# A change to a kernel

A Trainium2 kernel in raw Bass. Each change is traced through the code before it is run; then its result is given, and at the end why.

## The inputs

From the reference program:

~~~python
kernel_name = 'mk_seq_preln_d1_jaxref_r8_d3a063'
~~~

The reference program's inputs, by name, type and shape:

~~~text
L0_attn_hidden_states: float32 [16, 256, 128]
L0_attn_attn_norm_w: float32 [128]
L0_attn_Wq: float32 [128, 64]
L0_attn_Wk: float32 [128, 64]
L0_attn_Wv: float32 [128, 128]
L0_attn_Wg: float32 [128, 128]
L0_attn_Wgk1: float32 [128, 16]
L0_attn_Wgk2: float32 [16, 64]
L0_attn_bgk2: float32 [64]
L0_attn_gnorm_w: float32 [32]
L0_attn_Wo: float32 [128, 128]
L0_attn_mlp_norm_w: float32 [128]
L0_attn_W_gate: float32 [128, 352]
L0_attn_W_up: float32 [128, 352]
L0_attn_W_down: float32 [352, 128]
L0_ffn_ew: float32 [6, 3]
L0_ffn_act_w: float32 [6]
L0_ffn_We: float32 [20, 128, 128]
L0_ffn_be: float32 [20, 128]
L0_ffn_Wq: float32 [6, 128, 128]
L0_ffn_Wk: float32 [6, 128, 128]
L0_ffn_Wv: float32 [6, 128, 128]
L0_ffn_Wo: float32 [6, 128, 128]
L0_ffn_ln_g: float32 [128]
L0_ffn_ln_b: float32 [128]
~~~

## The kernel

This version passes the check below. Parts that the changes do not touch are left out, as marked.

~~~python
from contextlib import ExitStack
import numpy as np
import concourse.bass as bass
from concourse import mybir
ALU = mybir.AluOpType
ACT = mybir.ActivationFunctionType
AX_X = mybir.AxisListType.X
F32 = mybir.dt.float32
F32R = mybir.dt.float32r
BF16 = mybir.dt.bfloat16
U32 = mybir.dt.uint32
P = 128
D = 128
BATCH, T = 16, 256
TILES = BATCH * T // P
# ... lines 16 to 23 left out
TPI = 4
TOK = TPI * P
ITERS = TILES // TPI
BPI = TOK // T
# ... lines 28 to 30 left out
KT = T // P
# ... lines 32 to 47 left out
IN, OUT = 3, 7
# ... lines 49 to 52 left out
    out, at = [], 0
# ... lines 54 to 61 left out
def mlp_bank(m, j):
    first = 4 if isinstance(j, int) and j == ITERS - 1 else 6
# ... lines 64 to 66 left out
        self.sem, self.place, self.events = sem, place, events
    def at(self, n):
        return n * self.events + self.place
# ... lines 70 to 83 left out
def build(nc, a, consts, out):
    ds = bass.ds
    with ExitStack() as ctx:
# ... lines 87 to 90 left out
        bank = [ctx.enter_context(nc.psum_tensor(f"bank{n}", [P, 512], F32)) for n in range(8)]
# ... lines 92 to 122 left out
        st = [sb(f"st{r}", [P, JH, 2 * T], F32R) for r in range(STACKS)]
        hl = [sb(f"hl{n}", [P, 4, T], F32R) for n in range(2)]
        qk = [sb(f"qk{n}", [P, 2, T])[:, :, :] for n in range(2)]
        mxp = [sb(f"mxp{n}", [P, KT, 2, MROW, JH], BF16) for n in range(2)]
        mrows = [sb(f"mrows{n}", [MCOLS, T], BF16) for n in range(2)]
        mst = [sb(f"mst{n}", [P, JH, T], BF16) for n in range(2)]
# ... lines 129 to 134 left out
            def carve(*dims, rows=P):
                n = int(np.prod(dims))
                v = region[0:rows, at[0]:at[0] + n]
                at[0] += n
                assert at[0] <= UW, at[0]
                if len(dims) == 2:
                    v = v.rearrange("p (a b) -> p a b", a=dims[0])
                elif len(dims) == 3:
                    v = v.rearrange("p (a b c) -> p a b c", a=dims[0], b=dims[1])
                return v
            return carve, at
        carve, used = carver()
# ... lines 147 to 160 left out
        am = carve(TPI, GH * P)
        kvs = carve(BPI, 3, D, rows=QK)
        osb = carve(TOK)
        sq = carve(TOK)
        later = used[0]
        uu = carve(TOK)
        x2 = carve(TPI, D)
        nn = carve(TPI, D)
        nT = carve(TOK)
        eg = carve(2, TOK)
        hid = carve(MT, TOK)
        until = used[0]
        bst = carve(TPI, 6)
        mv = carve(2, TPI)
        sm = carve(3, TPI)
        ve = carve(2, TPI)
        rr = carve(2, TPI)
        rt = carve(2, TPI)
        ss = carve(TPI)
        ve2 = carve(TPI)
        rr2 = carve(TPI)
        rt2 = carve(TPI)
        first_end = used[0]
        carve, used = carver()
        used[0] = later
        wgk1 = carve(RANK)
        wgk1T = carve(P, rows=RANK)
        wgk2 = carve(QK, rows=RANK)
        assert used[0] <= until
        wqkv_raw = xT[:, 0:3 * NODES * D].rearrange("p (j c n) -> p j c n", j=3, c=NODES)
        wo_raw = xT[:, 18 * D:24 * D].rearrange("p (c n) -> p c n", c=NODES)
        weT = xT[:, 24 * D:30 * D].rearrange("p (b n) -> p b n", b=2)
        be_rows = xT[0:EDGES, 30 * D:31 * D]
        used[0] = first_end
        we_raw = carve(EDGES, D)
        wqk = carve(2 * NODES, D).rearrange("p (j c) n -> p j c n", j=2)
        carve, used = carver()
        probT = [carve(KT * H, T) for _ in range(2)]
        raw = carve(2 * T)
# ... lines 200 to 206 stand in the diff
        fmean = carve(KT)
        fve = carve(KT)
        fr = carve(KT)
        frt = carve(3, KT)
        node = carve(LIVE, NODES - 1, T)
        used[0] = max(used[0], first_end)
        vaug = [carve(KT, H * VW) for _ in range(VALS)]
        mx = [carve(KT * 2 * JH) for _ in range(2)]
        mrest = carve(KT * 2 * JH)
        x1n = carve(TPI, D)
        st2 = carve(TPI, 6)
        mv2 = carve(2, TPI)
        sm2 = carve(3, TPI)
        ve3 = carve(TPI)
        rr3 = carve(TPI)
        rt3 = carve(TPI)
        def names(text):
            return {n: sem(n) for n in text.split()}
        def chain(name, events):
            one, events = sem(name), events.split()
            return {e: Event(one, k + 1, len(events)) for k, e in enumerate(events)}
        L = names("x_first x_half x_in const_in wa_in gk_in wo_in mlp_in cols_in nodew_in scal_in ln_in")
        S = names("wa_ok we_t we_c fold_ps fold_ok be_c "
                  "bias_w am0 eps_ok one_ok ones_ok heads_ok scaled_ok prep_d")
        A = names("xn_ok h_ok hT_ps hT_ok z_ps b_ps eb_ok qkp_ps qke_ok qbd_ok "
                  "v_ps v_ok g_ps eg_ok sg_ok keT_ps keT_ok kv_ps am_ok "
                  "n_ok nT_ps nT_ok gate_ps up_ps eg2_ok si_ok hid_ok y_ps res_ok x1_ok xn2_ok "
                  "xT_ps xT_ok t1_ok xa_ok")
        B = names("qk_ps v_ps2 qk_ok hi_ok lo_ok vals_ok s_ps max_ok mhi_ok mrest_ok mmid_ok mlo_ok mt_ps mt_ok x_ps exp_ok pv_ok "
                  "node_ok vones out_ok out_stored last_stored")
# ... lines 237 to 243 stand in the diff
        A.update(chain("outs", "o_ps o_ok"))
        A.update(chain("heads", "sq_ok ms_ps msl_ok rstd_ok u_ok at_ps x2_ok ss_ok"))
        S.update(chain("gk", "gk1_t gk1_c gk_ps"))
        S.update(chain("bias", "bias_ps bias_c bo_ps bo_ok bias_f nb_b nb_ps"))
        B.update(chain("ctx", "raw_ok rawT_ps rec_ok ctxc_ok ctxT_ps ctxT_ok node_ps"))
        a_ps = [sem(f"a_ps{t}") for t in range(TPI)]
        stacked = [sem(f"stacked{r}") for r in range(STACKS)]
        m_in = [sem(f"m_in{n}") for n in range(2)]
        x_d = a["L0_attn_hidden_states"].rearrange("b t d -> (b t) d").rearrange("(n p) d -> p n d", p=P)
        out_d = out.rearrange("b t d -> (b t) d").rearrange("(n t p) d -> n p t d", t=KT, p=P)
        def col(v):
            return v.rearrange("(d a) -> d a", a=1)
        def slots(eng, body, prepare={}):
            for n in range(-1, 3):
                body(*(m if m >= 0 else None for m in (n + 1, n, n - 1, n - 2)))
                if n in prepare:
                    prepare[n]()
            with eng.Fori(3, ITERS - 1) as n:
                body(n + 1, n, n - 1, n - 2)
            for n in range(ITERS - 1, ITERS + 2):
                body(*(m if m < ITERS else None for m in (n + 1, n, n - 1, n - 2)))
                if n in prepare:
                    prepare[n]()
        class Step:
            def __init__(self, n):
                self.n = n
                self.c, self.lb = n % (NODES * LIVE) // LIVE, n % LIVE
                self.f = n // (NODES * LIVE) * LIVE + self.lb
                self.last = self.c == NODES - 1
            def nodes(self):
                whole, rest = divmod(self.n, NODES * LIVE)
                return whole * (NODES - 1) * LIVE + min(rest + 1, (NODES - 1) * LIVE)
            def uses(self, ring):
                return self.n // ring + 1
        def at_slot(t, behind):
            return Step(t - behind) if 0 <= t - behind < STEPS else None
        def node_slots(body):
            for t in range(EARLY, STEPS + W_AT):
                body(*stages(t))
        def stages(t):
            return (t, *(at_slot(t, n) for n in (0, S_AT, M_AT, X_AT, D_AT, Z_AT, W_AT)))
        def s_bank(s, k, e):
            return bank[S_RING[(s.n * UNITS + 2 * k + e) % len(S_RING)]]
        def x_bank(x, k, e):
            return bank[X_RING[(x.n * UNITS + 2 * k + e) % len(X_RING)]]
        def unit(k):
            return k // 2, k % 2
        def update(bb, c):
            at = (bb * 2 + c // 2) * D
# ... lines 293 to 298 stand in the diff
        def final_root(eng, z):
            f = z.f
            eng.wait_ge(B["fra"].sem, B["fra"].at(f))
            eng.tensor_tensor(frt[:, 0, :], fr, fr, ALU.mult)
            eng.tensor_scalar(frt[:, 1, :], fr, 1.5, None, ALU.mult)
            eng.tensor_scalar(frt[:, 2, :], fve, -0.5, None, ALU.mult).then_inc(B["frb"].sem, 1)
            eng.wait_ge(B["frb"].sem, B["frb"].at(f))
            eng.tensor_tensor(frt[:, 0, :], frt[:, 0, :], frt[:, 2, :], ALU.mult).then_inc(B["frc"].sem, 1)
            eng.wait_ge(B["frc"].sem, B["frc"].at(f))
            eng.tensor_tensor(frt[:, 0, :], frt[:, 0, :], fr, ALU.mult).then_inc(B["frd"].sem, 1)
            eng.wait_ge(B["frd"].sem, B["frd"].at(f))
            eng.tensor_tensor(fr, frt[:, 0, :], frt[:, 1, :], ALU.add).then_inc(B["fr_ok"].sem, 1)
            eng.wait_ge(B["fr_ok"].sem, B["fr_ok"].at(f))
            eng.tensor_tensor(fmean, fmean, fr, ALU.mult).then_inc(B["fnb_ok"].sem, 1)
        def final_scale(eng, w):
            f = w.f
            tiles = xall[:, ds(f * KT, KT), :]
            eng.wait_ge(B["fyn_ok"].sem, B["fyn_ok"].at(f))
            eng.tensor_tensor(fyn, fyn, lng[:, 0:1, :].to_broadcast([P, KT, D]), ALU.mult).then_inc(B["fg_ok"].sem, 1)
            eng.wait_ge(B["fg_ok"].sem, B["fg_ok"].at(f))
            eng.tensor_tensor(fyn, fyn, lng[:, 1:2, :].to_broadcast([P, KT, D]), ALU.add).then_inc(B["fb_ok"].sem, 1)
            eng.wait_ge(B["fb_ok"].sem, B["fb_ok"].at(f))
            eng.tensor_tensor(tiles, fyn, tiles, ALU.add).then_inc(B["out_ok"], 1)
        block = ctx.enter_context(nc.Block())
        @block.sync
        def _(sp):
            sp.dma_start(cst[:, :], consts).then_inc(L["const_in"], 16)
            sp.dma_start(xall[:, 0:TPI, :], x_d[:, 0:TPI, :]).then_inc(L["x_first"], 16)
            sp.dma_start(cols[:, 0:1], col(a["L0_attn_attn_norm_w"])).then_inc(L["cols_in"], 16)
            sp.dma_start(cols[:, 1:2], col(a["L0_attn_mlp_norm_w"])).then_inc(L["cols_in"], 16)
            for h in range(GH):
                sp.dma_start(cols[DV * h:DV * h + DV, 2:3], col(a["L0_attn_gnorm_w"])).then_inc(L["cols_in"], 16)
            sp.dma_start(wa[:, 0:QK], a["L0_attn_Wq"]).then_inc(L["wa_in"], 16)
            sp.dma_start(wa[:, QK:2 * QK], a["L0_attn_Wk"]).then_inc(L["wa_in"], 16)
            sp.dma_start(wa[:, 2 * QK:2 * QK + D], a["L0_attn_Wv"]).then_inc(L["wa_in"], 16)
            sp.dma_start(wa[:, 2 * QK + D:], a["L0_attn_Wg"]).then_inc(L["wa_in"], 16)
            sp.dma_start(wo[:, :], a["L0_attn_Wo"]).then_inc(L["wo_in"], 16)
            sp.dma_start(wgu[:, 0, :], a["L0_attn_W_gate"]).then_inc(L["mlp_in"], 16)
            sp.dma_start(wgu[:, 1, :], a["L0_attn_W_up"]).then_inc(L["mlp_in"], 16)
            sp.dma_start(wd[:, 0:2, :], a["L0_attn_W_down"][0:256, :].rearrange("(m p) d -> p m d", p=P)).then_inc(L["mlp_in"], 16)
# ... lines 339 to 375 left out
            for t in range(EARLY):
                phase(*stages(t))
# ... lines 378 to 382 left out
        def _(pool):
# ... lines 384 to 411 left out
            def split(a):
# ... lines 413 to 417 left out
                pool.tensor_tensor(to[:, 0::2, :], qk[a.n % 2], one_col[:, :].unsqueeze(2).to_broadcast([P, 2, T]), ALU.mult)\
# ... lines 419 to 459 left out
            def phase(t, a, s, m, x, d, z, w):
                if m is not None:
                    split_maxima(m)
                if w is not None and w.last and w.n < STEPS - 1:
# ... lines 464 to 466 left out
                here = z is not None and z.last and z.n < STEPS - 1
# ... lines 468 to 473 left out
            for t in range(EARLY):
                phase(*stages(t))
# ... lines 476 to 478 left out
        def _(act):
# ... lines 480 to 485 left out
            def first(f, i, k, j):
                if i is not None:
                    act.wait_ge(A["qke_ok"], i + 1)
                    for h in range(GH):
                        n = act.activation(qbd[:, h, :], qe, ACT.Copy, scale=head_mask[:, h:h + 1])
# ... lines 491 to 493 left out
                if k is not None:
# ... lines 495 to 499 left out
                    if f is None and i is None:
                        phase(*stages(0))
                if f is not None:
                    inverse_root(ve, rr, f, "ve_ok", "rl", "ra")
                if isinstance(i, int) and i == 1:
                    transposed_weights()
                if j is not None:
                    gate_tanh(j, 0)
                    gate_tanh(j, 1)
                    if f is None and i is None and k is None:
                        phase(*stages(2))
                if i is not None:
                    act.wait_ge(A["g_ps"], i + 1)
                    act.activation(sg, bank[0][:, :], ACT.Tanh, scale=0.5).then_inc(A["eg_ok"], 1)
# ... lines 514 to 523 left out
                if f is None and i is None and k is not None:
                    phase(*stages(1))
# ... lines 526 to 529 left out
                if f is not None:
# ... lines 531 to 533 left out
                    act.activation(za, za, ACT.Ln, bias=1.0).then_inc(A["l_ok"].sem, 1)
# ... lines 535 to 541 left out
                if i is not None:
                    act.wait_ge(S["eps_ok"], 1)
                    act.wait_ge(A["ms_ps"].sem, A["ms_ps"].at(i))
                    act.activation(sq, bank[5][:, :], ACT.Ln, bias=eps_col[:, 0:1]).then_inc(A["msl_ok"].sem, 1)
                    act.wait_ge(A["msl_ok"].sem, A["msl_ok"].at(i))
                    act.activation(sq, sq, ACT.Exp, scale=-0.5).then_inc(A["rstd_ok"].sem, 1)
                if f is not None:
                    act.wait_ge(A["b_ps"], f + 1)
                    act.activation(eb, bank[1][:, :], ACT.Exp, scale=sign_col).then_inc(A["eb_ok"], 1)
# ... lines 551 to 554 left out
            def inverse_root(v, r, n, ready, log, done, sems=A, scale=1.0):
                act.wait_ge(sems[ready].sem, sems[ready].at(n))
                act.activation(r, v, ACT.Ln, scale=scale).then_inc(sems[log].sem, 1)
                act.wait_ge(sems[log].sem, sems[log].at(n))
                act.activation(r, r, ACT.Exp, scale=-0.5).then_inc(sems[done].sem, 1)
            def copy_qk(a):
# ... lines 561 to 564 left out
                act.activation(qk[a.n % 2][:, 0, :], bank[IN][:, 0:T], ACT.Identity, bias=bcol[:, a.c, 1:2])
                act.activation(qk[a.n % 2][:, 1, :], bank[IN][:, T:2 * T], ACT.Identity, bias=bcol[:, a.c, 0:1]).then_inc(B["qk_ok"], 1)
            def copy_xT(j, of):
                act.wait_ge(A["xT_ps"], j + 1)
                act.activation(xT[:, ds(j * TOK, TOK)], bank[of][:, :], ACT.Copy).then_inc(A["xT_ok"], 1)
            def gate_tanh(j, m):
                act.wait_ge(A["gate_ps"], j * MT + m + 1)
                if m == 2:
                    act.wait_ge(A["hid_ok"], j * MT + m - 1)
                act.activation(eg[0:MROWS[m], m % 2, :], bank[mlp_bank(m, j)][0:MROWS[m], :], ACT.Tanh, scale=0.5).then_inc(A["eg2_ok"], 1)
            def transposed_weights():
                act.wait_ge(S["we_t"], 1)
                act.activation(beT, bank[6][:, 3 * D:3 * D + EDGES], ACT.Copy).then_inc(S["be_c"], 1)
                for c in range(NODES):
                    act.wait_ge(S["we_t"], c + 1)
                    if c >= 2:
                        act.wait_ge(S["fold_ps"], c - 1)
                    act.activation(weT[:, c % 2, :], bank[6 + c % 2][:, 0:3 * D], ACT.Copy).then_inc(S["we_c"], 1)
            def exps(x, k):
                g, kt = unit(k)
                for e in range(2):
                    u = x.n * UNITS + 2 * k + e
                    act.wait_ge(B["x_ps"], u + 1)
                    if x.n > 1 and k == 0 and e == 0:
                        act.wait_ge(B["pv_ok"], x.n - 1)
                    to = probT[x.n % 2][:, kt * H:kt * H + H, :].rearrange("p (j s) q -> p j s q", s=2)[:, 2 * g:2 * g + 2, e, :]
                    act.activation(to, x_bank(x, k, e)[:, :].rearrange("p (j q) -> p j q", j=2), ACT.Exp).then_inc(B["exp_ok"], 1)
            def copy_node(z):
                act.wait_ge(B["node_ps"].sem, B["node_ps"].at(z.n))
                act.activation(node[:, z.lb, z.c, :], bank[OUT][:, T:2 * T], ACT.Identity, bias=bcol[:, z.c, 2:3])\
                    .then_inc(B["node_ok"], 1)
            def copy_vals(m):
                act.wait_ge(B["v_ps2"], m.n + 1)
                if m.n < VALS:
                    act.wait_ge(B["vones"], m.n + 1)
                v = vaug[m.n % VALS].rearrange("p k (h w) -> p k h w", w=VW)
                act.activation(v[:, :, :, 0:DH], bank[IN][:, 0:T].rearrange("p (k h d) -> p k h d", k=KT, h=H), ACT.Copy).then_inc(B["vals_ok"], 1)
            def copy_ctxT(d):
                act.wait_ge(B["ctxT_ps"].sem, B["ctxT_ps"].at(d.n))
                act.activation(ctxT, bank[OUT][:, 0:T], ACT.Copy).then_inc(B["ctxT_ok"].sem, 1)
            def final_rows(z):
                act.wait_ge(B["fnb_ok"].sem, B["fnb_ok"].at(z.f))
# ... lines 607 to 613 stand in the diff
                    copy_node(z)
                if x is not None:
                    exps(x, 0)
                if t - 2 in TAILS:
                    copy_xT(TAILS[t - 2], IN)
                if x is not None:
                    exps(x, 1)
                if t - 1 in TAILS:
                    inverse_root(ve3, rr3, TAILS[t - 1], "ve3_ok", "r3l", "r3a")
                if z is not None and z.last:
                    inverse_root(fve, fr, z.f, "fve_ok", "frl", "fra", B)
                if a is not None:
                    copy_qk(a)
                if x is not None:
                    exps(x, 2)
                if d is not None:
                    copy_ctxT(d)
                if m is not None:
                    copy_vals(m)
                if x is not None:
                    exps(x, 3)
                if z is not None and z.last:
                    final_rows(z)
            slots(act, first)
            act.preload_act_table_set(LOGS)
            node_slots(phase)
        @block.vector
        def _(dve):
            def scale_q(c):
                return scal[:, 3 * c:3 * c + 1]
            def first(f, i, k, j):
                if k is not None:
                    dve.wait_ge(A["t1_ok"], k + 1)
                    dve.wait_ge(A["rstd_ok"].sem, A["rstd_ok"].at(k))
                    dve.tensor_tensor(uu, osb, sq, ALU.mult).then_inc(A["u_ok"].sem, 1)
                if i is not None:
                    dve.wait_ge(A["eb_ok"], i + 1)
                    dve.wait_ge(A["qkp_ps"], i + 1)
                    dve.tensor_tensor(qke, bank[2][:, :], eb, ALU.mult).then_inc(A["qke_ok"], 1)
                if k is not None:
                    dve.wait_ge(A["at_ps"].sem, A["at_ps"].at(k))
                    dve.wait_ge(A["xn_ok"], k + 1)
                    if j is not None:
                        dve.wait_ge(A["res_ok"], j + 1)
                    dve.tensor_tensor(x2, quads(5), xn, ALU.add).then_inc(A["x2_ok"].sem, 1)
                if f is not None:
                    if i is None:
                        dve.wait_ge(L["x_first"], 16)
                    elif isinstance(f, int) and f < ITERS // 2:
                        dve.wait_ge(L["x_half"], 16)
                    else:
                        dve.wait_ge(L["x_in"], 16)
                    for t in range(TPI):
                        n = dve.bn_stats(bst[:, t, :], xall[:, ds(TPI * f + t, 1), :])
                    n.then_inc(A["bn1"].sem, 1)
                    moments(bst, mv, sm, f, "bn1", "sm1", "sd1", "mv1")
                    dve.wait_ge(A["mv1"].sem, A["mv1"].at(f))
                    dve.tensor_scalar(ve[:, 0, :], mv[:, 1, :], LN_EPS, None, ALU.add)
                    dve.tensor_scalar(ve[:, 1, :], mv[:, 1, :], 1.0 + RMS_EPS, RMS_EPS * LN_EPS, ALU.mult, ALU.add).then_inc(A["ve_ok"].sem, 1)
                if k is not None:
# ... lines 674 to 679 stand in the diff
                    if i is not None:
                        dve.wait_ge(A["xn_ok"], i + 1)
                    dve.tensor_tensor(xs, rr[:, 0, :], ve[:, 1, :], ALU.mult).then_inc(A["xa_ok"], 1)
                    dve.wait_ge(A["xa_ok"], f + 1)
                    dve.tensor_tensor(xs, xs, rr[:, 1, :], ALU.mult)
                    for t in range(TPI):
                        n = dve.tensor_scalar(hh[:, t, :], xall[:, ds(TPI * f + t, 1), :].squeeze(1), mv[:, 0, t:t + 1], rr[:, 1, t:t + 1],
                                              ALU.subtract, ALU.mult)
                    n.then_inc(A["h_ok"], 1)
                    if i is None:
                        scale_first()
                if isinstance(i, int) and i == 0:
                    dve.wait_ge(L["wo_in"], 16)
# ... lines 693 to 707 stand in the diff
                if i is not None:
                    dve.wait_ge(A["kv_ps"], 2 * i + 2)
                    for bb in range(BPI):
                        for c in range(3):
                            n = dve.scalar_tensor_tensor(kvs[:, bb, c, :], update(bb, c), ends(bb, c), state_mask, ALU.mult, ALU.mult)
                    n.then_inc(A["kvs_ok"].sem, 1)
                if j is not None:
                    silu_gate(j, 2)
                    times_up(j, 2)
                    if f is None and i is None and k is None:
                        maxes(stages(2)[2], 2)
                        maxes(stages(2)[2], 3)
                if i is not None:
                    for c, (got, did) in ((1, ("kvs_ok", "s2_ok")), (2, ("s2_ok", "s3_ok"))):
                        dve.wait_ge(A[got].sem, A[got].at(i))
                        for bb in range(BPI):
                            n = dve.scalar_tensor_tensor(kvs[:, bb, c, :], kvs[:, bb, c - 1, :], ends(bb, c), kvs[:, bb, c, :],
                                                         ALU.mult, ALU.add)
                        n.then_inc(A[did].sem, 1)
                    dve.wait_ge(A["eg_ok"], i + 1)
                    dve.scalar_tensor_tensor(sg, sg, 1.0, bank[0][:, :], ALU.add, ALU.mult).then_inc(A["sg_ok"], 1)
                if i is not None:
                    scores(i, 2)
                    scores(i, 3)
                if j is not None:
                    add_mlp(j)
                    if f is None and i is None:
                        return
                    x1_stats(j)
                if f is not None:
                    dve.wait_ge(A["z_ps"], f + 1)
                    zps = bank[1][:, 0:TPI * QK].rearrange("p (t k) -> p t k", t=TPI)
                    dve.tensor_tensor(zb, zps, bgk[:, :].unsqueeze(1).to_broadcast([P, TPI, QK]), ALU.add).then_inc(A["zb_ok"].sem, 1)
                    dve.wait_ge(A["zb_ok"].sem, A["zb_ok"].at(f))
                    dve.scalar_tensor_tensor(za, zb, -1.0, zb, ALU.mult, ALU.min).then_inc(A["za_ok"].sem, 1)
                if j is not None:
                    x1_moments(j)
                if f is not None:
                    dve.wait_ge(A["l_ok"].sem, A["l_ok"].at(f))
# ... lines 747 to 761 left out
            def newton(eng, v, r, t, n, first, second, third, done, A=A):
                eng.wait_ge(A[first].sem, A[first].at(n))
                eng.tensor_tensor(t, r, r, ALU.mult).then_inc(A[second].sem, 1)
                eng.wait_ge(A[second].sem, A[second].at(n))
                eng.scalar_tensor_tensor(t, t, -0.5, v, ALU.mult, ALU.mult).then_inc(A[third].sem, 1)
                eng.wait_ge(A[third].sem, A[third].at(n))
                eng.scalar_tensor_tensor(r, t, 1.5, r, ALU.add, ALU.mult).then_inc(A[done].sem, 1)
            def ends(bb, c):
                at = bb * T + (c + 1) * CHUNK - 1
# ... lines 771 to 776 left out
            def x1_stats(j):
                dve.wait_ge(L["x_in"], 16)
                dve.wait_ge(A["x1_ok"], j + 1)
                for t in range(TPI):
                    n = dve.bn_stats(st2[:, t, :], xall[:, ds(TPI * j + t, 1), :])
# ... lines 782 to 793 left out
            def silu_gate(j, m):
                n = MROWS[m]
                dve.wait_ge(A["eg2_ok"], j * MT + m + 1)
                dve.scalar_tensor_tensor(eg[0:n, m % 2, :], eg[0:n, m % 2, :], 1.0, bank[mlp_bank(m, j)][0:n, :], ALU.add, ALU.mult)\
                    .then_inc(A["si_ok"], 1)
# ... lines 799 to 803 left out
            def scores(i, t):
                dve.wait_ge(S["am0"], 1)
                dve.wait_ge(a_ps[t], i + 1)
                dve.copy_predicated(am[:, t, :], causal, bank[[4, 2][t % 2]][:, :]).then_inc(A["am_ok"], 1)
# ... lines 808 to 814 left out
            def scale_weights():
                dve.wait_ge(L["mlp_in"], 64)
                dve.tensor_scalar(wgu[:, 0, :], wgu[:, 0, :], cols[:, 1:2], None, ALU.mult)
                dve.tensor_scalar(wgu[:, 1, :], wgu[:, 1, :], cols[:, 1:2], 0.5, ALU.mult, ALU.mult)
                dve.wait_ge(L["scal_in"], 32)
                for c in range(NODES):
                    dve.wait_ge(S["fold_ps"], c + 1)
                    src = bank[3 + c % 2]
                    dve.tensor_scalar(w_fold[:, c, 0, :], src[:, 0:D], scale_q(c), float(DH) ** -0.5, ALU.mult, ALU.mult)
                    for j in range(1, 3):
                        k = dve.tensor_scalar(w_fold[:, c, j, :], src[:, j * D:(j + 1) * D], scal[:, 3 * c + j:3 * c + j + 1], None, ALU.mult)
                    k.then_inc(S["fold_ok"], 1)
# ... lines 827 to 840 left out
                dve.tensor_tensor(bcol[:, :, 2:3], bank[7][:, 64:64 + NODES].unsqueeze(2), scal[:, 18:24].unsqueeze(2), ALU.mult)\
                    .then_inc(S["bo_ok"].sem, 1)
                dve.wait_ge(S["bo_ok"].sem, S["bo_ok"].at(0))
                dve.wait_ge(S["bias_w"], 1)
                dve.tensor_tensor(bcol[:, :, 2:3], bcol[:, :, 2:3], bprod[:, :, 3:4], ALU.add).then_inc(S["bias_f"].sem, 1)
                dve.wait_ge(S["bias_f"].sem, S["bias_f"].at(0))
                dve.tensor_copy(nb5w, bcol[:, NODES - 1, 2:3].to_broadcast([P, D])).then_inc(S["nb_b"].sem, 1)
            def last_bias():
                dve.wait_ge(S["nb_ps"].sem, S["nb_ps"].at(0))
                dve.tensor_copy(nb5[:, :], bank[6][:, 256:256 + D]).then_inc(S["prep_d"], 1)
            def maxes(s, k):
                qt, g = unit(k)
                for e in range(2):
                    dve.wait_ge(B["s_ps"], s.n * UNITS + 2 * k + e + 1)
                    old = at_slot(s.n, 2)
                    if old is not None and k == 0 and e == 0:
                        dve.wait_ge(B["mlo_ok"], old.n + 1)
                    to = (qt * 2 + e) * JH + 2 * g
                    dve.tensor_reduce(mx[s.n % 2][:, to:to + 2], s_bank(s, k, e)[:, :].rearrange("p (j k) -> p j k", j=2), AX_X, ALU.max,
                                      negate=True).then_inc(B["max_ok"], 1)
            def copy_raw(d):
                dve.wait_ge(B["pv_ok"], d.n + 1)
                if d.n > 0:
                    dve.wait_ge(B["rawT_ps"].sem, B["rawT_ps"].at(d.n - 1))
                dve.tensor_copy(raw, bank[OUT][:, :]).then_inc(B["raw_ok"].sem, 1)
            def copy_rows(m):
                dve.wait_ge(B["mt_ps"], m.n + 1)
                old = at_slot(m.n, 2)
                if old is not None:
                    dve.wait_ge(m_in[old.n % 2], 32 * old.uses(2))
                dve.tensor_copy(mrows[m.n % 2][:, :], bank[IN][0:MCOLS, 0:P].bitcast(BF16)).then_inc(B["mt_ok"], 1)
            def normalise(d):
                dve.wait_ge(B["rawT_ps"].sem, B["rawT_ps"].at(d.n))
                t = bank[OUT][:, :].rearrange("p (a w) -> p a w", w=VW)
                dve.reciprocal(rec, t[:, :, DH]).then_inc(B["rec_ok"].sem, 1)
                if d.n > 0:
                    dve.wait_ge(B["ctxT_ps"].sem, B["ctxT_ps"].at(d.n - 1))
                dve.wait_ge(B["rec_ok"].sem, B["rec_ok"].at(d.n))
                dve.tensor_tensor(ctxc.rearrange("p t (h d) -> p (t h) d", h=H), t[:, :, 0:DH],
# ... lines 880 to 902 stand in the diff
                if w is not None and w.n == STEPS - 1:
                    dve.wait_ge(L["ln_in"], 32)
                    final_scale(dve, w)
                if m is not None:
                    copy_rows(m)
                if d is not None:
                    copy_raw(d)
                if s is not None:
                    maxes(s, 1)
                if d is not None:
                    normalise(d)
                if s is not None:
                    maxes(s, 2)
                    maxes(s, 3)
                if t in TAILS:
                    x1_stats(TAILS[t])
                    x1_moments(TAILS[t])
                if t - 1 in TAILS:
                    x1_norm(TAILS[t - 1])
            slots(dve, first, {1: biases, 2: last_bias})
            node_slots(phase)
        @block.tensor
        def _(pe):
            def mm(o, w, x, start=True, stop=True, skip=False):
                return pe.matmul(o, w, x, start=start, stop=stop, skip_group_check=skip)
            pe.wait_ge(L["const_in"], 16)
            pe.wait_ge(L["gk_in"], 48)
            pe.transpose(bank[6][0:RANK, 0:P], wgk1, ident).then_inc(S["gk1_t"].sem, 1)
            pe.wait_ge(S["gk1_c"].sem, S["gk1_c"].at(0))
            mm(bank[6][:, 128:128 + QK], wgk1T, wgk2).then_inc(S["gk_ps"].sem, 1)
            def first(f, i, k, j):
                if j is not None:
                    pe.wait_ge(A["nT_ok"], j + 1)
                    gate(j, 0)
                if k is not None:
                    pe.wait_ge(A["u_ok"].sem, A["u_ok"].at(k))
                    for t in range(TPI):
                        n = mm(bank[5][:, t * P:(t + 1) * P], uu[:, t * P:(t + 1) * P], wo[:, :])
                    n.then_inc(A["at_ps"].sem, 1)
                    if f is None and i is None:
                        project_qk(stages(0)[1])
                if i is not None:
                    pe.wait_ge(A["qke_ok"], i + 1)
                    mm(bank[0][:, :], wa[:, 2 * QK + D:], hT).then_inc(A["g_ps"], 1)
                    for t in range(TPI):
                        n = pe.transpose(bank[2][:, t * QK:(t + 1) * QK], ke[:, t * P:(t + 1) * P], ident[QK:2 * QK, QK:2 * QK])
                    n.then_inc(A["keT_ps"], 1)
                if j is not None:
                    if not (isinstance(j, int) and j in (0, ITERS - 1)):
                        pe.wait_ge(A["xT_ok"], j)
                    gate(j, 1)
                if isinstance(i, int) and i == 1:
                    fold_weights()
                if i is not None:
                    pe.wait_ge(L["const_in"], 16)
                    pe.wait_ge(A["keT_ok"], i + 1)
                    pe.wait_ge(A["v_ok"], i + 1)
                    for odd in range(2):
                        r = CHUNK * odd
                        for bb in range(BPI):
                            for c in range(odd, 3, 2):
                                t = bb * KT + c // 2
                                n = mm(update(bb, c), keT[r:r + CHUNK, t, :], vsb[r:r + CHUNK, t, :])
                        n.then_inc(A["kv_ps"], 1)
                    pe.wait_ge(A["qbd_ok"], i + 1)
                    for t in range(2):
# ... lines 969 to 974 stand in the diff
                        scores(stages(2)[2], 1)
                        project_qk(stages(2)[1])
                    for m in range(2):
                        pe.wait_ge(A["si_ok"], j * MT + m + 1)
                        up(j, m)
                    pe.wait_ge(A["hid_ok"], j * MT + 1)
                    gate(j, 2)
                    pe.wait_ge(A["hid_ok"], j * MT + 2)
                    up(j, 2)
# ... lines 984 to 993 stand in the diff
                        pe.wait_ge(A["nT_ok"], k + 1)
                    for t in range(TPI):
                        n = pe.transpose(bank[5][:, t * P:(t + 1) * P], hh[:, t, :], ident)
                    n.then_inc(A["hT_ps"], 1)
                if j is not None:
                    if f is None and i is None and k is None:
                        scores(stages(2)[2], 2)
                        scores(stages(2)[2], 3)
                    mlp_out(j)
                    if f is None and i is None:
                        return
                if f is not None:
                    pe.wait_ge(A["hT_ok"], f + 1)
                    if i is not None:
                        pe.wait_ge(A["kvs_ok"].sem, A["kvs_ok"].at(i))
                    if i is None:
                        pe.wait_ge(S["wa_ok"], 1)
                    for t in range(TPI):
                        n = mm(bank[1][:, t * QK:(t + 1) * QK], hT[:, t * P:(t + 1) * P], wz[:, :])
                    n.then_inc(A["z_ps"], 1)
                if i is not None:
                    pe.wait_ge(A["sg_ok"], i + 1)
                    pe.wait_ge(A["s3_ok"].sem, A["s3_ok"].at(i))
                    for t in range(TPI):
                        pe.wait_ge(A["am_ok"], TPI * i + t + 1)
                        for h in range(GH):
                            mm(bank[0][DV * h:DV * h + DV, t * P:(t + 1) * P], vsb[:, t, DV * h:DV * h + DV],
                               am[:, t, h * P:(h + 1) * P], stop=False, skip=True)
                        for cc in range(2):
                            c = 2 * (t % KT) + cc
                            if c > 0:
                                at = t * P + cc * CHUNK
                                n = mm(bank[0][:, at:at + CHUNK], kvs[:, t // KT, c - 1, :], qe[:, at:at + CHUNK],
                                       start=False, skip=True)
                    n.then_inc(A["o_ps"].sem, 1)
                if f is not None:
                    mm(bank[2][:, :], wa[:, 0:2 * QK], hT).then_inc(A["qkp_ps"], 1)
                    for t in range(TPI):
                        n = mm(bank[4][:, t * P:(t + 1) * P], hT[:, t * P:(t + 1) * P], wa[:, 2 * QK:2 * QK + D])
# ... lines 1033 to 1062 left out
            def source(s, n):
                return xT[:, s.f * T:s.f * T + T] if n < 0 else node[:, s.lb, n, :]
            def project_qk(a):
# ... lines 1066 to 1069 left out
                if a.c == 0:
                    pe.wait_ge(A["xT_ok"], a.f * T // TOK + 1)
# ... lines 1072 to 1077 left out
                mm(bank[IN][:, 0:T], w_fold[:, a.c, 1, :], source(a, g[1]))
                mm(bank[IN][:, T:2 * T], w_fold[:, a.c, 0, :], source(a, g[0])).then_inc(B["qk_ps"], 1)
# ... lines 1080 to 1088 left out
            def heads_scores(i, t):
                mm(bank[[4, 2][t % 2]][:, :].rearrange("p (h c) -> p h c", h=GH), ke[:, t * P:(t + 1) * P],
                   qbd[:, :, t * P:(t + 1) * P]).then_inc(a_ps[t], 1)
# ... lines 1092 to 1132 left out
            def scores(s, k):
                qt, g = unit(k)
                r = s.n % STACKS
                if k == 0:
                    pe.wait_ge(stacked[r], 96 * s.uses(STACKS))
                for e in range(2):
                    before = s.n * UNITS + 2 * k + e - len(S_RING)
                    if before >= 0:
                        pe.wait_ge(B["max_ok"], before + 1)
                for n in range(2):
                    for e in range(2):
                        rows, j = slice(HALF * e, HALF * e + KROWS), 2 * g + n
                        i = mm(s_bank(s, k, e)[:, n * T:n * T + T], st[r][rows, j, T + qt * P:T + qt * P + P], st[r][rows, j, 0:T])
                        if n == 1:
                            i.then_inc(B["s_ps"], 1)
            def weights(x, k):
# ... lines 1149 to 1160 left out
                for n in range(2):
                    for e in range(2):
                        rows, j = slice(HALF * e, HALF * e + KROWS), 2 * g + n
                        i = mm(x_bank(x, k, e)[:, n * T:n * T + T], st[r][rows, j, kt * P:kt * P + P], st[r][rows, j, T:2 * T],
# ... lines 1165 to 1177 left out
            def pv(d):
                pe.wait_ge(B["exp_ok"], d.n * UNITS + UNITS)
                pe.wait_ge(B["vals_ok"], d.n + 1)
                if d.n > 0:
                    old = Step(d.n - 1)
                    if old.last:
                        pe.wait_ge(B["fin_read"].sem, B["fin_read"].at(old.f))
                    else:
                        pe.wait_ge(B["node_ok"], old.nodes())
                for g in range(2):
                    for kt in range(KT):
                        for j in range(GCOL):
                            h = g * GCOL + j
                            k = mm(bank[OUT][32 * j:32 * j + 32, g * T:(g + 1) * T], vaug[d.n % VALS][:, kt, VW * h:VW * h + VW],
                                   probT[d.n % 2][:, kt * H + h, :], start=(kt == 0), stop=(kt == KT - 1), skip=True)
                k.then_inc(B["pv_ok"], 1)
            def transpose_raw(d):
                pe.wait_ge(B["raw_ok"].sem, B["raw_ok"].at(d.n))
                for qt in range(KT):
                    for g in range(2):
                        to = (qt * 2 + g) * P
                        k = pe.transpose(bank[OUT][:, to:to + P], raw[:, g * T + qt * P:g * T + (qt + 1) * P], ident)
                k.then_inc(B["rawT_ps"].sem, 1)
            def transpose_ctx(d):
                pe.wait_ge(B["ctxc_ok"].sem, B["ctxc_ok"].at(d.n))
                for qt in range(KT):
                    k = pe.transpose(bank[OUT][:, qt * P:(qt + 1) * P], ctxc[:, qt, :], ident)
                k.then_inc(B["ctxT_ps"].sem, 1)
            def project(d):
                to, prev = bank[OUT], source(d, GRAPH[d.c]["src"][0])
                pe.wait_ge(B["ctxT_ok"].sem, B["ctxT_ok"].at(d.n))
                if not d.last:
                    mm(to[:, T:2 * T], w_res[:, d.c, :], prev, stop=False)
                    mm(to[:, T:2 * T], w_out[:, d.c, :], ctxT, start=False).then_inc(B["node_ps"].sem, 1)
                else:
                    for t in range(KT):
                        r, o = slice(t * P, (t + 1) * P), slice(T + t * P, T + (t + 1) * P)
# ... lines 1215 to 1217 left out
            def phase(t, a, s, m, x, d, z, w):
                def burst(k):
                    if s is not None:
                        scores(s, k)
# ... lines 1222 to 1253 left out
def kernel(**inputs):
# ... lines 1255 to 1264 left out
    out = nc.dram_tensor("out_0", (BATCH, T, D), F32, kind="ExternalOutput").ap()
# ... lines 1266 to 1268 left out
~~~

## The check

Each version is built for the chip and then run in the instruction-level simulator with its race detector on. The run must end, and the outputs must be finite and agree with the reference within bounds. A version can fail by a data race, a semaphore race, a deadlock, NaN or inf, wrong values, a read of memory that it has not written, or a refusal by the build. The simulator fills memory that was never written with NaN and refuses most reads of bytes that still belong to an earlier tile.

## Change 1, to the kernel above

~~~diff
--- before.py
+++ after.py
@@ -200,7 +200,7 @@
         rec = carve(KT * H)
         ctxc = carve(KT, D)
         ctxT = carve(T)
-        fy = carve(KT, D)
+        fy = [carve(KT, D) for _ in range(2)]
         fyn = carve(KT, D)
         fst = carve(KT, 6)
         fag = carve(KT, 2)
@@ -237,7 +237,8 @@
         A.update(chain("ln1", "bn1 sm1 sd1 mv1 ve_ok rl ra rb rc rstd1_ok"))
         A.update(chain("rms2", "ve2_ok r2l r2a r2b r2c rstd2_ok"))
         A.update(chain("ln2", "bn2 sm2 sd2 mv2 ve3_ok r3l r3a r3b r3c rstd3_ok"))
-        B.update(chain("fin", "fin_read fbn fag_ok fve_ok frl fra frb frc frd fr_ok fnb_ok fyn_ok"))
+        B.update(chain("fsum", "fin_read fbn fag_ok"))
+        B.update(chain("fin", "fve_ok frl fra frb frc frd fr_ok fnb_ok fyn_ok"))
         B.update(chain("fout", "fg_ok fb_ok"))
         A.update(chain("logsig", "zb_ok za_ok e_ok l_ok gl_ok"))
         A.update(chain("state", "kvs_ok s2_ok s3_ok"))
@@ -293,6 +294,8 @@
             return bank[[3, 1][c % 2]][0:QK, at:at + D]
         def final_norm(eng, z):
             f = z.f
+            if f > 0:
+                eng.wait_ge(B["fyn_ok"].sem, B["fyn_ok"].at(f - 1))
             eng.wait_ge(B["fag_ok"].sem, B["fag_ok"].at(f))
             eng.tensor_scalar(fmean, fag[:, :, 0], -1.0, None, ALU.mult)
             eng.tensor_scalar(fve, fag[:, :, 1], 1.0, FFN_LN_EPS, ALU.mult, ALU.add).then_inc(B["fve_ok"].sem, 1)
@@ -607,7 +610,7 @@
                 if z.f > 0:
                     act.wait_ge(B["out_ok"], z.f)
                 for t in range(KT):
-                    n = act.activation(fyn[:, t, :], fy[:, t, :], ACT.Identity, scale=fr[:, t:t + 1], bias=fmean[:, t:t + 1])
+                    n = act.activation(fyn[:, t, :], fy[z.f % 2][:, t, :], ACT.Identity, scale=fr[:, t:t + 1], bias=fmean[:, t:t + 1])
                 n.then_inc(B["fyn_ok"].sem, 1)
             def phase(t, a, s, m, x, d, z, w):
                 if z is not None and not z.last:
@@ -674,6 +677,15 @@
                     dve.wait_ge(A["ss_ok"].sem, A["ss_ok"].at(k))
                     dve.tensor_scalar(ve2, ss, 1.0 / D, RMS_EPS, ALU.mult, ALU.add).then_inc(A["ve2_ok"].sem, 1)
                     newton(dve, ve2, rr2, rt2, k, "r2a", "r2b", "r2c", "rstd2_ok")
+                if i is not None:
+                    scores(i, 0)
+                    scores(i, 1)
+                if j is not None:
+                    silu_gate(j, 0)
+                    silu_gate(j, 1)
+                    if f is None and i is None and k is None:
+                        maxes(stages(2)[2], 0)
+                        maxes(stages(2)[2], 1)
                 if f is not None:
                     newton(dve, ve, rr, rt, f, "ra", "rb", "rc", "rstd1_ok")
                     dve.wait_ge(A["rstd1_ok"].sem, A["rstd1_ok"].at(f))
@@ -693,15 +705,6 @@
                     dve.tensor_scalar(wo[:, :], wo[:, :], cols[:, 2:3], 0.5, ALU.mult, ALU.mult)
                 if isinstance(i, int) and i == 1:
                     scale_weights()
-                if j is not None:
-                    silu_gate(j, 0)
-                    silu_gate(j, 1)
-                    if f is None and i is None and k is None:
-                        maxes(stages(2)[2], 0)
-                        maxes(stages(2)[2], 1)
-                if i is not None:
-                    scores(i, 0)
-                    scores(i, 1)
                 if j is not None:
                     times_up(j, 0)
                     times_up(j, 1)
@@ -880,23 +883,28 @@
                                   rec.unsqueeze(2).to_broadcast([P, KT * H, DH]), ALU.mult).then_inc(B["ctxc_ok"].sem, 1)
             def final_sum(z):
                 dve.wait_ge(B["node_ps"].sem, B["node_ps"].at(z.n))
-                if z.f > 0:
-                    dve.wait_ge(B["fyn_ok"].sem, B["fyn_ok"].at(z.f - 1))
-                dve.tensor_tensor(fy, bank[OUT][:, T:2 * T].rearrange("p (t d) -> p t d", t=KT),
+                if z.f > 1:
+                    dve.wait_ge(B["fyn_ok"].sem, B["fyn_ok"].at(z.f - 2))
+                dve.tensor_tensor(fy[z.f % 2], bank[OUT][:, T:2 * T].rearrange("p (t d) -> p t d", t=KT),
                                   nb5[:, :].unsqueeze(1).to_broadcast([P, KT, D]), ALU.add).then_inc(B["fin_read"].sem, 1)
+            def final_stats(z):
                 dve.wait_ge(B["fin_read"].sem, B["fin_read"].at(z.f))
                 for t in range(KT):
-                    k = dve.bn_stats(fst[:, t, :], fy[:, t, :])
+                    k = dve.bn_stats(fst[:, t, :], fy[z.f % 2][:, t, :])
                 k.then_inc(B["fbn"].sem, 1)
                 dve.wait_ge(B["fbn"].sem, B["fbn"].at(z.f))
+                if z.f > 0:
+                    dve.wait_ge(B["fve_ok"].sem, B["fve_ok"].at(z.f - 1))
                 for t in range(KT):
                     k = dve.bn_aggr(fag[:, t, :], fst[:, t, :])
                 k.then_inc(B["fag_ok"].sem, 1)
             def phase(t, a, s, m, x, d, z, w):
+                if z is not None and z.last:
+                    final_sum(z)
                 if s is not None:
                     maxes(s, 0)
                 if z is not None and z.last:
-                    final_sum(z)
+                    final_stats(z)
                     if z.n == STEPS - 1:
                         final_norm(dve, z)
                         final_root(dve, z)
@@ -969,6 +977,10 @@
                         heads_scores(i, t)
                 if k is not None and f is not None or i is not None and k is not None:
                     transpose_n(k)
+                if i is not None:
+                    for t in range(2, TPI):
+                        pe.wait_ge(A["am_ok"], TPI * i + t - 1)
+                        heads_scores(i, t)
                 if j is not None:
                     if f is None and i is None and k is None:
                         scores(stages(2)[2], 0)
@@ -984,10 +996,6 @@
                 if k is not None and f is None and i is None:
                     transpose_n(k)
                     project_qk(stages(1)[1])
-                if i is not None:
-                    for t in range(2, TPI):
-                        pe.wait_ge(A["am_ok"], TPI * i + t - 1)
-                        heads_scores(i, t)
                 if f is not None:
                     pe.wait_ge(A["h_ok"], f + 1)
                     if k is not None:
~~~

### Trace

1. Hunks in the diff's order.
 - `fy` becomes two carved buffers (`KT*D` = 256 more fp32 columns, 1 KiB).
 - Chain `fin` (12 events) splits into `fsum` (`fin_read fbn fag_ok`, 3) and `fin` (9).
 - `final_norm` gains a wait on `fyn_ok` of f-1.
 - ACT `final_rows` reads `fy[z.f % 2]`.
 - DVE `first`: `scores(i,0)`, `scores(i,1)`, `silu_gate(j,0/1)` and tail `maxes` 0 and 1 move ahead of the `newton`/`hh` block, hence also ahead of the `wo` scaling and `scale_weights()`.
 - The same lines leave their old place after `scale_weights()`.
 - `final_sum` is split. Its wait becomes `fyn_ok` of f-2, it moves ahead of `maxes(s, 0)`, and `final_stats` waits on `fve_ok` of f-1.
 - PE `first`: `heads_scores(i, 2..3)` moves ahead of the `j` block; the old copy goes.

2. `fy` carve. The growth is 1 KiB, guarded by `assert at[0] <= UW`; `UW` is not printed. Part of it may be absorbed by `used[0] = max(used[0], first_end)`. No total can be formed.

3. Split chains. `at(n)` is `n*events+place`. For f=0, `fin_read`, `fbn`, `fag_ok` are 1, 2, 3; for f=1 they are 4, 5, 6. All three increments come from DVE. In `fin`, `fve_ok` is 1 and `fyn_ok` is 9 for f=0; `fve_ok` of f=1 is 10. Could `fve_ok` of f=1 be counted before f=0 finishes its nine? `final_norm` now has `eng.wait_ge(B["fyn_ok"].sem, B["fyn_ok"].at(f - 1))`, so value 9 is reached first. The count holds.

4. Is `fy` overwritten early? For f=2, slot 0 was last read by `final_rows` of f=0, whose `n.then_inc(B["fyn_ok"].sem, 1)` gives 9, and `final_sum` waits on `fyn_ok.at(0)` = 9. Closed. `fst` at f=1: bn_stats waits for fsum>=4, which includes `fag_ok` of f=0 at 3, so the earlier bn_aggr has finished. `fag` at f=1: bn_aggr waits for `fve_ok.at(0)`, which is raised by the later of the two reads in `final_norm`. `fmean`, `fve` and `fr` of the next f follow `fyn_ok`. Nothing in this group is left unordered.

5. `final_sum` before `maxes(s, 0)`. It waits for `node_ps` of z. The PE order of `project` against its score bursts lies in left-out lines, so this cannot be settled by line. ACT already runs `copy_node(z)` before `exps(x, 0)`, which needs the same chain early for non-last nodes.

6. The DVE move in `first`, run by slot. `slots` calls n=-1: (0,None,None,None); n=0: f=1, i=0; n=1: f=2, i=1, k=0, j=None. At i=0, DVE `scores(0,0)` waits for `a_ps[0]`>=1. PE reaches `heads_scores(0,0)` after `qke_ok`, `keT_ok`, `v_ok` and `qbd_ok`. `qke_ok` is raised earlier in the DVE slot. None of the printed lines there needs `newton` of f=1 or the `wo` scaling. No cycle shows at i=0.

7. At i=1 (slot n=1), DVE order is now: `uu`, `qke`, `x2`, bn work, `newton` of k, then `scores(1,0)` with `dve.wait_ge(a_ps[t], i + 1)`, that is `a_ps[0]`>=2. Only later come `newton` of f and then `if isinstance(i, int) and i == 1: scale_weights()`. On PE in this slot the order is: g, keT, then `if isinstance(i, int) and i == 1: fold_weights()`, then the kv matmuls, then `heads_scores(1,0)`, which carries `.then_inc(a_ps[t], 1)`. So `a_ps[0]` reaches 2 only after `fold_weights()` has been issued in full on PE.

8. Can `fold_weights()` finish without `scale_weights()`? Its body is left out, but its consumer is printed: for c in 0..5 (`scal` columns 0..17 at stride 3, `for c in range(NODES)`), DVE waits `fold_ps` c+1, reads `src = bank[3 + c % 2]` and raises `fold_ok`. Six nodes pass through two banks: c=2 reuses bank 3, c=3 bank 4. PE must therefore hold the c=2 matmul until DVE has read c=0, which is `fold_ok`>=1. The Trainium skill's PSUM page says the chip does not arbitrate between TensorE writing and VectorE reading one bank, so only a wait keeps the passing kernel race-free.

9. Could PE avoid that wait some other way, for example by another signal? After the folding, `heads_scores(1,0)` itself writes `bank[[4, 2][0]]`, that is bank 4, whose c=5 data `scale_weights()` must read first; the kv `update` also writes bank 3 (`bank[[3, 1][c % 2]]`), which holds c=4. Any ordering that protects those reads makes `a_ps[0]`=2 depend on `scale_weights()` having run. ACT's `transposed_weights` adds the same pacing: for c>=2 it waits `fold_ps` c-1, and PE's later folds read `weT` from it.

10. The circle at i=1: DVE sits at `a_ps[0]`>=2 ahead of `scale_weights()`. PE sits inside or just after `fold_weights()`, needing `fold_ok`, which only `scale_weights()` raises. Before the change DVE ran `scale_weights()` first, then `scores(i, 0)`, so PE was released. VectorE's queue is strict FIFO by the Trainium skill's PSUM page, so the later `scale_weights()` cannot overtake the wait. ACT and Pool raise neither count. Both queues stop.

11. Remaining PE move: `heads_scores(i, 2)` waits `am_ok` >= 4i+1, raised by DVE `scores(i,0)`, which now comes before the `j` block's `silu_gate`. The order agrees on both engines. In the j slots, `silu_gate(j,0)` follows `scores(i,1)`, and `gate(j,0)` and `gate(j,1)` are early on PE. These do not add a cycle.

12. Weighing. The final-norm double buffering is ordered by steps 3 and 4, and the carve and the `project` position stay unproved. The stop at i=1 is met in the third slot, before any of the node work, and holds on every schedule because both queues are in order. The one unprinted link is PE's wait on `fold_ok`, and the two-bank reuse leaves no race-free alternative. A hang is forecast.

Verdict before the run: it deadlocks (chance of passing: 4 in 100).

### Result

The version deadlocked.

~~~text
DeadlockException: Deadlock detected!
simulate(): machine quiescent with 24 timeline(s) still parked — deadlock:
  Core 0: PE waits for DVE, DVE waits for PE.
  The program has branches, so an instruction said to be still to come may never run.
  Core 0: PE is stuck at I-10082 (Matmult, kernel.py:935): fold_ok (Sem116) is 0 and must be >= 1. DVE I-6398 (TensorScalarPtr, kernel.py:828) would add 1, but comes 18 instructions after I-6372, where DVE is stuck; 5 more instructions would add to it.
  Core 0: DVE is stuck at I-6372 (CopyPredicated, kernel.py:810): a_ps0 (Sem196) is 1 and must be >= 2. PE I-10120 (Matmult, kernel.py:935) would add 1, but comes 29 instructions after I-10082, where PE is stuck; 3 more instructions would add to it.
  Core 0: 
~~~

## Trying a fix

Step 10 found this circle: PE waits at `fold_ok` 0 for 1 inside `fold_weights()`, while DVE waits at `a_ps0` 1 for 2 in `scores(1, 0)`, 18 instructions before its raiser. The repair must run `scale_weights()` before that score wait, keeping the moved scores early.

~~~diff
--- before.py
+++ after.py
@@ -678,4 +678,6 @@
                     dve.tensor_scalar(ve2, ss, 1.0 / D, RMS_EPS, ALU.mult, ALU.add).then_inc(A["ve2_ok"].sem, 1)
                     newton(dve, ve2, rr2, rt2, k, "r2a", "r2b", "r2c", "rstd2_ok")
+                if isinstance(i, int) and i == 1:
+                    scale_weights()
                 if i is not None:
                     scores(i, 0)
@@ -704,6 +706,4 @@
                     dve.wait_ge(L["wo_in"], 16)
                     dve.tensor_scalar(wo[:, :], wo[:, :], cols[:, 2:3], 0.5, ALU.mult, ALU.mult)
-                if isinstance(i, int) and i == 1:
-                    scale_weights()
                 if j is not None:
                     times_up(j, 0)
~~~

DVE raises `fold_ok` before it waits for `a_ps0`, so PE can leave `fold_weights()`. ACT reaches `transposed_weights()` after `ve_ok`, which DVE raises earlier in the slot, so no new circle shows. Counts and carved space stay unchanged. The node phases have not run yet: the place of `project` in left-out PE lines and the split final-norm chains could hide a second fault, but their printed waits order the shared buffers. Chance of passing: 85 in 100.

The patched version passed the check.

The pass confirms that the circle is gone and that none remains behind it in the simulator; the patched version was not run on a chip. The patch cures the fault and keeps every moved wait. It gives up one thing: in the trip `i == 1`, `scale_weights()` still goes ahead of the first scores, and now also ahead of `newton` of `f` and the `hh` work. No hunk was tested alone. The 18 instructions named in the try run from DVE's stop to the instruction that raises `fold_ok`; the instruction that raises `a_ps0` is on PE, 29 after PE's stop.

## Why change 1 failed

The deciding rule is that an engine cannot run past its own unmet wait. The PSUM page of the Trainium skill gives strict FIFO for VectorE and in-order MATMULs for TensorE.

A chip would hang too, since the waits are real semaphore waits on in-order queues. That was not run.

The trace in hindsight. Steps 7 to 10 decided it, and they hold on the deciding points: step 7 put `a_ps[0]`>=2 ahead of `scale_weights()`, and step 8 derived the wait on `fold_ok` from six nodes sharing two banks. Step 8 rested on the left-out body of `fold_weights()`; the message confirms PE's wait. Step 9's statement that later folds read `weT` also rests on left-out lines, and the result does not show it. Step 10 left open "inside or just after `fold_weights()`"; a wait for only the first of the six `fold_ok` increments points to inside. The doubts of steps 2 and 5, the carve and the place of `project`, are settled for the simulator: the patched version keeps both changes and passes.

To carry over. When waiting work is moved earlier on one engine's queue, list the producer calls it now precedes, including calls made only in one trip such as `i == 1`. Then check whether the awaited count depends on one of those, directly or through other engines.
